# A change to a kernel

A Trainium2 kernel in Tile for eight cores. Each change is traced through the code before it is run; then its result is given, and at the end why.

## The inputs

From the reference program:

~~~python
kernel_name = 'mk_flamingo_gated_d1_seqx_r8_244991'
~~~

The reference program's inputs, by name, type and shape, before any split over the cores:

~~~text
x: bfloat16 [2, 512, 128]
ctx_768: bfloat16 [2, 154, 96]
g_xattn: bfloat16 [1]
g_ffn: bfloat16 [1]
L0_xattn_Wq: bfloat16 [128, 128]
L0_xattn_bq: bfloat16 [128]
L0_xattn_Wk: bfloat16 [96, 128]
L0_xattn_bk: bfloat16 [128]
L0_xattn_Wv: bfloat16 [96, 128]
L0_xattn_bv: bfloat16 [128]
L0_xattn_Wo: bfloat16 [128, 128]
L0_xattn_bo: bfloat16 [128]
L0_ffn_gate_w: bfloat16 [128, 8]
L0_ffn_w1: bfloat16 [8, 128, 512]
L0_ffn_b1: bfloat16 [8, 512]
L0_ffn_w2: bfloat16 [8, 512, 128]
L0_ffn_b2: bfloat16 [8, 128]
~~~

## The kernel

This version passes the check below.

~~~python
import numpy as np
import ml_dtypes
from concourse import mybir
BF = mybir.dt.bfloat16
F16 = mybir.dt.float16
F32 = mybir.dt.float32
AF = mybir.ActivationFunctionType
OP = mybir.AluOpType
AX = mybir.AxisListType
def input_shard_spec():
    return {
        "x": ("core_a", ("core_b", "hbm"), None),
        "ctx_768": ("core_a", None, None),
    }
def _consts():
    c = np.zeros((128, 404), np.float32)
    c[:, 0:128] = np.eye(128)
    c[:, 128:256] = np.eye(128) - 1.0 / 128
    p = np.arange(128)
    for j in range(4):
        c[:, 256 + j] = ((p // 8) % 4) == j
    for h in range(16):
        c[:, 260 + h] = (p // 8) == h
    c[:, 276:404] = 1.0
    return c.astype(ml_dtypes.bfloat16)
def kernel(tc, ins, outs):
    nc = tc.nc
    out = outs[0]
    pe, dve, act, pool = nc.tensor, nc.vector, nc.scalar, nc.gpsimd
    const_d = nc.inline_tensor(_consts(), name="const_pack")
    with tc.sbuf_pool(name="sb", bufs=1) as sb, tc.psum_pool(name="ps", bufs=1) as ps:
        def S(shape, dt, name):
            return sb.tile(shape, dt, name=name)
        def P(shape, dt, name, bank):
            return ps.tile(shape, dt, name=name, offset=bank * 2048)
        cst = S([128, 404], BF, "cst")
        x_s = S([128, 128], BF, "x_s")
        c_s = S([128, 96], BF, "c_s")
        c_r = S([32, 96], BF, "c_r")
        wk = S([97, 128], BF, "wk")
        wv = S([97, 128], BF, "wv")
        wq = S([128, 128], BF, "wq")
        wo = S([128, 128], BF, "wo")
        bq = S([128, 1], BF, "bq")
        bo = S([128, 1], BF, "bo")
        gw = S([128, 8], BF, "gw")
        g2 = S([128, 2], BF, "g2")
        w1 = S([128, 8, 512], BF, "w1")
        w2 = S([128, 8, 4, 128], BF, "w2")
        b1z = S([128, 512], BF, "b1z")
        b2z = S([128, 128], BF, "b2z")
        ctx = ins["ctx_768"]
        nc.sync.dma_start(out=x_s[:], in_=ins["x"][0, :, :])
        nc.scalar.dma_start(out=cst[:], in_=const_d[:, :])
        nc.sync.dma_start(out=c_s[:], in_=ctx[0, 0:128, :])
        nc.scalar.dma_start(out=c_r[0:26, :], in_=ctx[0, 128:154, :])
        nc.sync.dma_start(out=wk[0:96, :], in_=ins["L0_xattn_Wk"][:, :])
        nc.scalar.dma_start(out=wq[:], in_=ins["L0_xattn_Wq"][:, :])
        nc.sync.dma_start(out=wk[96:97, :], in_=ins["L0_xattn_bk"][:].unsqueeze(0))
        nc.scalar.dma_start(out=bq[:], in_=ins["L0_xattn_bq"][:].unsqueeze(1))
        nc.sync.dma_start(out=wv[0:96, :], in_=ins["L0_xattn_Wv"][:, :])
        nc.scalar.dma_start(out=wo[:], in_=ins["L0_xattn_Wo"][:, :])
        nc.sync.dma_start(out=wv[96:97, :], in_=ins["L0_xattn_bv"][:].unsqueeze(0))
        act.preload_act_table_set("natural_log_exp_and_others")
        pool.memset(b1z[:], 0.0)
        pool.memset(b2z[:], 0.0)
        nc.gpsimd.dma_start(out=g2[:, 0:1], in_=ins["g_xattn"][:].unsqueeze(0).to_broadcast([128, 1]))
        nc.gpsimd.dma_start(out=g2[:, 1:2], in_=ins["g_ffn"][:].unsqueeze(0).to_broadcast([128, 1]))
        nc.gpsimd.dma_start(out=gw[:], in_=ins["L0_ffn_gate_w"][:, :])
        nc.gpsimd.dma_start(out=bo[:], in_=ins["L0_xattn_bo"][:].unsqueeze(1))
        w1_d = ins["L0_ffn_w1"].rearrange("e d h -> d e h")
        w2_d = ins["L0_ffn_w2"].rearrange("e (p c) d -> p e (c d)", c=4)
        for i in range(2):
            nc.sync.dma_start(out=w1[:, 4 * i : 4 * i + 4, :], in_=w1_d[:, 4 * i : 4 * i + 4, :])
        for i in range(2):
            nc.sync.dma_start(out=w2[:, 4 * i : 4 * i + 4, :, :].rearrange("p e c d -> p e (c d)"), in_=w2_d[:, 4 * i : 4 * i + 4, :])
        nc.gpsimd.dma_start(out=b1z[0:8, :], in_=ins["L0_ffn_b1"][:, :])
        nc.gpsimd.dma_start(out=b2z[0:8, :], in_=ins["L0_ffn_b2"][:, :])
        ident = cst[:, 0:128]
        cmat = cst[:, 128:256]
        ones = cst[:, 276:404]
        cT = S([97, 256], BF, "cT")
        dve.memset(cT[:], 0.0)
        dve.memset(cT[96:97, 0:128], 1.0)
        dve.memset(cT[96:97, 128:256].rearrange("p (g k) -> p g k", g=4)[:, :, 0:26], 1.0)
        Rl = S([128, 4, 128], F16, "Rl")
        pool.memset(Rl[:], 0.0)
        Vm = S([128, 4, 160], F16, "Vm")
        pool.memset(Vm[:], 0.0)
        Vr = S([128, 544], F16, "Vr")
        pool.memset(Vr[:], 0.0)
        OM = S([128, 160], F16, "OM")
        dve.memset(OM[:], 0.0)
        dve.memset(OM[:].rearrange("p (j f) -> p j f", f=40)[:, :, 0:8], 1.0)
        OR = S([128, 544], F16, "OR")
        dve.memset(OR[:], 0.0)
        for g in range(4):
            dve.memset(OR[32 * g : 32 * g + 26, :].rearrange("p (c f) -> p c f", f=136)[:, :, 32 * g : 32 * g + 8], 1.0)
        OH = S([128, 128], F16, "OH")
        pool.memset(OH[:], 0.0)
        p_xT = P([128, 128], BF, "p_xT", 0)
        pe.transpose(p_xT[:], x_s[:], ident)
        xT = S([128, 128], BF, "xT")
        dve.tensor_copy(xT[:], p_xT[:])
        st1 = S([128, 6], F32, "st1")
        ag1 = S([128, 2], F32, "ag1")
        dve.bn_stats(st1[:], x_s[:])
        dve.bn_aggr(ag1[:], st1[:])
        eps = S([128, 1], F32, "eps")
        pool.memset(eps[:], 1e-5)
        ln1 = S([128, 1], F32, "ln1")
        rs1 = S([128, 1], F32, "rs1")
        act.activation(ln1[:], ag1[:, 1:2], AF.Ln, bias=eps[:])
        act.activation(rs1[:], ln1[:], AF.Exp, scale=-0.5)
        p_W = P([128, 128], F32, "p_W", 5)
        pe.matmul(p_W[:], lhsT=cmat, rhs=wq[:])
        wqc = S([128, 128], F16, "wqc")
        act.activation(wqc[:], p_W[:], AF.Copy)
        p_XW = P([128, 128], F32, "p_XW", 3)
        pe.matmul(p_XW[:], lhsT=xT[:], rhs=wqc[:])
        XW = S([128, 128], F16, "XW")
        act.activation(XW[:], p_XW[:], AF.Copy)
        dg1 = S([128, 128], F16, "dg1")
        dve.tensor_scalar(dg1[:], ident, rs1[:], None, OP.mult)
        p_Q = P([128, 128], F32, "p_Q", 5)
        pe.matmul(p_Q[:], lhsT=XW[:], rhs=dg1[:])
        QT = S([128, 128], F16, "QT")
        dve.tensor_scalar(QT[:], p_Q[:], bq[:], None, OP.add)
        p_cT = P([96, 160], BF, "p_cT", 1)
        pe.transpose(p_cT[:, 0:128], c_s[:], ident)
        pe.transpose(p_cT[:, 128:154], c_r[0:26, :], cst[0:26, 0:26])
        act.activation(cT[0:96, 0:128], p_cT[:, 0:128], AF.Copy)
        dve.tensor_copy(
            cT[0:96, 128:256].rearrange("p (g k) -> p g k", g=4)[:, :, 0:26],
            p_cT[:, 128:154].unsqueeze(1).to_broadcast([96, 4, 26]),
        )
        p_K = P([128, 160], F32, "p_K", 2)
        pe.matmul(p_K[:], lhsT=wk[:], rhs=cT[:, 0:160])
        Km = S([128, 4, 160], F16, "Km")
        maskf = S([128, 4], F32, "maskf")
        pool.tensor_copy(maskf[:], cst[:, 256:260])
        for j in range(4):
            if j % 2 == 0:
                dve.tensor_scalar(Km[:, j, :], p_K[:], maskf[:, j : j + 1], None, OP.mult)
            else:
                act.activation(Km[:, j, :], p_K[:], AF.Copy, scale=maskf[:, j : j + 1])
        for g in range(4):
            s = slice(32 * g, 32 * g + 32)
            pool.tensor_copy(Rl[s, :, 32 * g : 32 * g + 32], Km[s, :, 128:160])
        p_V = P([128, 256], F32, "p_V", 4)
        pe.matmul(p_V[:, 0:128], lhsT=cT[:, 0:128], rhs=wv[:])
        pe.matmul(p_V[:, 128:256], lhsT=cT[:, 128:256], rhs=wv[:])
        dve.tensor_copy(
            Vm[:].rearrange("p q (j f) -> p q j f", f=40)[:, :, :, 0:8],
            p_V[:, 0:128].rearrange("p (q j d) -> p q j d", q=4, j=4),
        )
        for g in range(4):
            s = slice(32 * g, 32 * g + 32)
            o = Vr[s, :].rearrange("p (c f) -> p c f", f=136)[:, :, 32 * g : 32 * g + 8]
            i = p_V[s, 128 + 32 * g : 160 + 32 * g].rearrange("p (c d) -> p c d", c=4)
            dve.tensor_copy(o, i)
        ga = S([128, 2], F32, "ga")
        gsn = S([128, 2], F32, "gsn")
        gt = S([128, 2], F32, "gt")
        dve.scalar_tensor_tensor(ga[:], g2[:], -1.0, g2[:], OP.mult, OP.max)
        dve.tensor_scalar(gsn[:], g2[:], 0.0, 2.0, OP.is_ge, OP.mult)
        ge = S([128, 2], F32, "ge")
        act.activation(ge[:], ga[:], AF.Exp, scale=-2.0)
        gd = S([128, 2], F32, "gd")
        gr = S([128, 2], F32, "gr")
        gn = S([128, 2], F32, "gn")
        dve.tensor_scalar(gd[:], ge[:], 1.0, None, OP.add)
        dve.reciprocal(gr[:], gd[:])
        dve.tensor_scalar(gn[:], ge[:], -1.0, 1.0, OP.mult, OP.add)
        dve.scalar_tensor_tensor(gn[:], gsn[:], -1.0, gn[:], OP.add, OP.mult)
        dve.tensor_tensor(gt[:], gn[:], gr[:], OP.mult)
        M = S([128, 264], F16, "M")
        pool.tensor_copy(M[:, 0:128], cmat)
        pool.tensor_copy(M[:, 136:264], ident)
        p_g = P([128, 8], F32, "p_g", 7)
        pe.matmul(p_g[:], lhsT=cmat, rhs=gw[:])
        dve.tensor_copy(M[:, 128:136], p_g[:])
        p_oT = P([128, 128], BF, "p_oT", 6)
        pe.transpose(p_oT[:], wo[:], ident)
        woT = S([128, 128], BF, "woT")
        dve.tensor_copy(woT[:], p_oT[:])
        p_wm = P([128, 264], F32, "p_wm", 6)
        pe.matmul(p_wm[:], lhsT=woT[:], rhs=M[:])
        WoM = S([128, 264], F16, "WoM")
        dve.tensor_scalar(WoM[:], p_wm[:], gt[:, 0:1], None, OP.mult)
        p_bo = P([1, 264], F32, "p_bo", 7)
        pe.matmul(p_bo[:], lhsT=bo[:], rhs=M[:])
        boM = S([1, 264], F16, "boM")
        dve.tensor_scalar(boM[:], p_bo[:], gt[0:1, 0:1], None, OP.mult)
        p_S = P([128, 4, 512], F32, "p_S", 0)
        for j in range(4):
            for q in range(4):
                s = slice(32 * q, 32 * q + 32)
                pe.matmul(p_S[:, q, 128 * j : 128 * j + 128], lhsT=Km[s, j, 0:128], rhs=QT[s, :])
        p_R = P([128, 4, 128], F32, "p_R", 4)
        for c in range(4):
            pe.matmul(p_R[:, c, :], lhsT=Rl[:, c, :], rhs=QT[:])
        Pm = S([128, 4, 4, 128], BF, "Pm")
        Pr = S([128, 4, 128], BF, "Pr")
        p_O = P([128, 128], F32, "p_O", 5)
        p_Z = P([128, 128], F32, "p_Z", 7)
        sc = float(8 ** -0.5)
        for j in (0, 1, 4, 2, 3):
            if j < 4:
                act.activation(Pm[:, j, :, :], p_S[:, :, 128 * j : 128 * j + 128], AF.Exp, scale=sc)
                for q in range(4):
                    s = slice(32 * q, 32 * q + 32)
                    kw = dict(start=j == 0, stop=j == 3, skip_group_check=True)
                    pe.matmul(p_O[s, :], lhsT=Vm[:, q, 32 * j : 32 * j + 32], rhs=Pm[:, j, q, :], **kw)
                for q in range(4):
                    s = slice(32 * q, 32 * q + 32)
                    kw = dict(start=j == 0, stop=j == 3, skip_group_check=True)
                    pe.matmul(p_Z[s, :], lhsT=OM[:, 32 * j : 32 * j + 32], rhs=Pm[:, j, q, :], **kw)
            else:
                act.activation(Pr[:], p_R[:], AF.Exp, scale=sc)
                for c in range(4):
                    kw = dict(start=False, stop=False, skip_group_check=True)
                    pe.matmul(p_O[:], lhsT=Vr[:, 128 * c : 128 * c + 128], rhs=Pr[:, c, :], **kw)
                    pe.matmul(p_Z[:], lhsT=OR[:, 128 * c : 128 * c + 128], rhs=Pr[:, c, :], **kw)
        rZ = S([128, 128], F32, "rZ")
        oT = S([128, 128], F16, "oT")
        dve.reciprocal(rZ[:], p_Z[:])
        dve.tensor_tensor(oT[:], p_O[:], rZ[:], OP.mult)
        p_X = P([128, 264], F32, "p_X", 6)
        pe.matmul(p_X[:], lhsT=xT[:], rhs=M[:], start=True, stop=False)
        pe.matmul(p_X[:], lhsT=cst[0:1, 276:404], rhs=boM[:], start=False, stop=False)
        pe.matmul(p_X[:], lhsT=oT[:], rhs=WoM[:], start=False, stop=True)
        sq = S([128, 128], F32, "sq")
        ssq = S([128, 1], F32, "ssq")
        ln2 = S([128, 1], F32, "ln2")
        rs2 = S([128, 1], F32, "rs2")
        act.activation(sq[:], p_X[:, 0:128], AF.Square, accum_out=ssq[:])
        act.activation(ln2[:], ssq[:], AF.Ln, scale=1.0 / 128, bias=eps[:])
        act.activation(rs2[:], ln2[:], AF.Exp, scale=-0.5)
        act.preload_act_table_set("gelu_and_others")
        mx = S([128, 1], F32, "mx")
        dve.tensor_reduce(mx[:], p_X[:, 128:136], AX.X, OP.max)
        oh32 = S([128, 8], F32, "oh32")
        dve.tensor_scalar(oh32[:], p_X[:, 128:136], mx[:], None, OP.is_equal)
        dve.tensor_copy(OH[:, 0:8], oh32[:])
        dg = S([128, 8, 128], F16, "dg")
        for e in range(8):
            if e % 4 == 3:
                pool.tensor_scalar(dg[:, e, :], ident, oh32[:, e : e + 1], None, OP.mult)
            else:
                dve.tensor_scalar(dg[:, e, :], ident, oh32[:, e : e + 1], None, OP.mult)
        xn = S([128, 128], F16, "xn")
        dve.tensor_scalar(xn[:], p_X[:, 0:128], rs2[:], None, OP.mult)
        p_oh = P([128, 128], F32, "p_oh", 5)
        pe.matmul(p_oh[:], lhsT=OH[:], rhs=ident)
        ohT = S([128, 128], F16, "ohT")
        act.activation(ohT[:], p_oh[:], AF.Copy)
        xm = S([128, 8, 128], F16, "xm")
        for i in range(2):
            p_m = P([128, 4, 128], F32, f"p_m{i}", i)
            pe.matmul(p_m[:], lhsT=xn[:], rhs=dg[:, 4 * i : 4 * i + 4, :])
            if i == 0:
                dve.tensor_copy(xm[:, 0:4, :], p_m[:])
            else:
                act.activation(xm[:, 4:8, :], p_m[:], AF.Copy)
        hx = S([128, 1], F32, "hx")
        hr = S([128, 1], F32, "hr")
        dve.tensor_scalar(hr[:], rs2[:], 0.5, None, OP.mult)
        dve.scalar_tensor_tensor(hx[:], mx[:], -1.0, hr[:], OP.mult, OP.mult)
        th = S([128, 8], F32, "th")
        act.activation(th[:], p_X[:, 128:136], AF.Tanh, scale=hr[:], bias=hx[:])
        td = S([128, 8], F32, "td")
        tr = S([128, 8], F32, "tr")
        te = S([128, 8], F32, "te")
        ts = S([128, 1], F32, "ts")
        tw = S([128, 1], F32, "tw")
        Gs = S([128, 8], F32, "Gs")
        sg = S([128, 1], F32, "sg")
        dve.tensor_scalar(td[:], th[:], -1.0, 1.0, OP.mult, OP.add)
        dve.reciprocal(tr[:], td[:])
        dve.scalar_tensor_tensor(te[:], th[:], 1.0, tr[:], OP.add, OP.mult)
        dve.tensor_reduce(ts[:], te[:], AX.X, OP.add)
        dve.reciprocal(tw[:], ts[:])
        dve.tensor_tensor(sg[:], tw[:], gt[:, 1:2], OP.mult)
        dve.tensor_scalar(Gs[:], oh32[:], sg[:], None, OP.mult)
        x1 = S([128, 128], F32, "x1")
        act.activation(x1[:], p_X[:, 136:264], AF.Copy)
        h = S([128, 4, 128], BF, "h")
        b1v = b1z[:].rearrange("p (m c) -> p m c", c=4)
        for c in range(4):
            p_h = P([128, 128], F32, f"p_h{c}", 2 + (c % 2))
            pe.matmul(p_h[:], lhsT=b1v[:, :, c], rhs=ohT[:], start=True, stop=False)
            for e in range(8):
                w1v = w1[:, e, :].rearrange("p (m c) -> p m c", c=4)
                pe.matmul(p_h[:], lhsT=w1v[:, :, c], rhs=xm[:, e, :], start=False, stop=e == 7)
            act.activation(h[:, c, :], p_h[:], AF.Gelu)
        p_B = P([128, 128], F32, "p_B", 4)
        pe.matmul(p_B[:], lhsT=ohT[:], rhs=b2z[:])
        acc = S([128, 128], F32, "acc0")
        dve.scalar_tensor_tensor(acc[:], p_B[:], sg[:], x1[:], OP.mult, OP.add)
        mine = S([128, 128], BF, "mine")
        for e in range(8):
            p_Y = P([128, 128], F32, f"p_Y{e}", (0, 1, 5, 7)[e % 4])
            for c in range(4):
                pe.matmul(p_Y[:], lhsT=h[:, c, :], rhs=w2[:, e, c, :], start=c == 0, stop=c == 3)
            nacc = mine if e == 7 else S([128, 128], F32, f"acc{e + 1}")
            dve.scalar_tensor_tensor(nacc[:], p_Y[:], Gs[:, e : e + 1], acc[:], OP.mult, OP.add)
            acc = nacc
        every = S([128, 1024], BF, "every")
        with tc.collective(replica_groups=[list(range(8))], shared_outs=[every[:]], sems=1) as cc:
            (recv,) = cc.sems
            cc.remote_dma_broadcast_einops(every[:], mine[:], remote_sem=recv, repeat="R (p f) d -> S (R p) (f d)", sizes={"f": 8})
            cc.wait_inc(recv, 16, acquire=[every[:]])
        nc.sync.dma_start(out=out[:, :, :].flatten().rearrange("(p f) -> p f", p=128), in_=every[:])
~~~

## The check

Each version is built for the chip and then run in the instruction-level simulator with its race detector on. The run must end, and the outputs must be finite and agree with the reference within bounds. A version can fail by a data race, a semaphore race, a deadlock, NaN or inf, wrong values, a read of memory that it has not written, or a refusal by the build. The simulator fills memory that was never written with NaN and refuses most reads of bytes that still belong to an earlier tile. Tile gives a tile its slot at its first write; tiles of one tag take their slots in the order in which the code first writes them, while other ready work may be reordered; a deadlock over slots is found when the kernel is built.

## Change 1, to the kernel above

~~~diff
--- before.py
+++ after.py
@@ -1,9 +1,8 @@
-import numpy as np
-import ml_dtypes
 from concourse import mybir
 BF = mybir.dt.bfloat16
 F16 = mybir.dt.float16
 F32 = mybir.dt.float32
+I32 = mybir.dt.int32
 AF = mybir.ActivationFunctionType
 OP = mybir.AluOpType
 AX = mybir.AxisListType
@@ -12,31 +11,20 @@
         "x": ("core_a", ("core_b", "hbm"), None),
         "ctx_768": ("core_a", None, None),
     }
-def _consts():
-    c = np.zeros((128, 404), np.float32)
-    c[:, 0:128] = np.eye(128)
-    c[:, 128:256] = np.eye(128) - 1.0 / 128
-    p = np.arange(128)
-    for j in range(4):
-        c[:, 256 + j] = ((p // 8) % 4) == j
-    for h in range(16):
-        c[:, 260 + h] = (p // 8) == h
-    c[:, 276:404] = 1.0
-    return c.astype(ml_dtypes.bfloat16)
 def kernel(tc, ins, outs):
     nc = tc.nc
     out = outs[0]
     pe, dve, act, pool = nc.tensor, nc.vector, nc.scalar, nc.gpsimd
-    const_d = nc.inline_tensor(_consts(), name="const_pack")
     with tc.sbuf_pool(name="sb", bufs=1) as sb, tc.psum_pool(name="ps", bufs=1) as ps:
         def S(shape, dt, name):
             return sb.tile(shape, dt, name=name)
-        def P(shape, dt, name, bank):
-            return ps.tile(shape, dt, name=name, offset=bank * 2048)
-        cst = S([128, 404], BF, "cst")
+        def P(shape, dt, name, bank, off=0):
+            return ps.tile(shape, dt, name=name, offset=bank * 2048 + off)
+        ident = S([128, 128], BF, "ident")
+        onesb = S([128, 128], BF, "onesb")
+        cmat = S([128, 128], BF, "cmat")
         x_s = S([128, 128], BF, "x_s")
-        c_s = S([128, 96], BF, "c_s")
-        c_r = S([32, 96], BF, "c_r")
+        c_s = S([77, 192], BF, "c_s")
         wk = S([97, 128], BF, "wk")
         wv = S([97, 128], BF, "wv")
         wq = S([128, 128], BF, "wq")
@@ -49,46 +37,43 @@
         w2 = S([128, 8, 4, 128], BF, "w2")
         b1z = S([128, 512], BF, "b1z")
         b2z = S([128, 128], BF, "b2z")
-        ctx = ins["ctx_768"]
+        dve.memset(onesb[:], 1.0)
+        dve.memset(b1z[:], 0.0)
+        dve.memset(b2z[:], 0.0)
+        act.preload_act_table_set("natural_log_exp_and_others")
         nc.sync.dma_start(out=x_s[:], in_=ins["x"][0, :, :])
-        nc.scalar.dma_start(out=cst[:], in_=const_d[:, :])
-        nc.sync.dma_start(out=c_s[:], in_=ctx[0, 0:128, :])
-        nc.scalar.dma_start(out=c_r[0:26, :], in_=ctx[0, 128:154, :])
+        nc.sync.dma_start(out=wq[:], in_=ins["L0_xattn_Wq"][:, :])
+        nc.sync.dma_start(out=c_s[:], in_=ins["ctx_768"][0, :, :].rearrange("(p t) d -> p (t d)", t=2))
         nc.sync.dma_start(out=wk[0:96, :], in_=ins["L0_xattn_Wk"][:, :])
-        nc.scalar.dma_start(out=wq[:], in_=ins["L0_xattn_Wq"][:, :])
-        nc.sync.dma_start(out=wk[96:97, :], in_=ins["L0_xattn_bk"][:].unsqueeze(0))
-        nc.scalar.dma_start(out=bq[:], in_=ins["L0_xattn_bq"][:].unsqueeze(1))
         nc.sync.dma_start(out=wv[0:96, :], in_=ins["L0_xattn_Wv"][:, :])
-        nc.scalar.dma_start(out=wo[:], in_=ins["L0_xattn_Wo"][:, :])
-        nc.sync.dma_start(out=wv[96:97, :], in_=ins["L0_xattn_bv"][:].unsqueeze(0))
-        act.preload_act_table_set("natural_log_exp_and_others")
-        pool.memset(b1z[:], 0.0)
-        pool.memset(b2z[:], 0.0)
-        nc.gpsimd.dma_start(out=g2[:, 0:1], in_=ins["g_xattn"][:].unsqueeze(0).to_broadcast([128, 1]))
-        nc.gpsimd.dma_start(out=g2[:, 1:2], in_=ins["g_ffn"][:].unsqueeze(0).to_broadcast([128, 1]))
-        nc.gpsimd.dma_start(out=gw[:], in_=ins["L0_ffn_gate_w"][:, :])
-        nc.gpsimd.dma_start(out=bo[:], in_=ins["L0_xattn_bo"][:].unsqueeze(1))
+        nc.sync.dma_start(out=wo[:], in_=ins["L0_xattn_Wo"][:, :])
         w1_d = ins["L0_ffn_w1"].rearrange("e d h -> d e h")
         w2_d = ins["L0_ffn_w2"].rearrange("e (p c) d -> p e (c d)", c=4)
         for i in range(2):
             nc.sync.dma_start(out=w1[:, 4 * i : 4 * i + 4, :], in_=w1_d[:, 4 * i : 4 * i + 4, :])
-        for i in range(2):
             nc.sync.dma_start(out=w2[:, 4 * i : 4 * i + 4, :, :].rearrange("p e c d -> p e (c d)"), in_=w2_d[:, 4 * i : 4 * i + 4, :])
-        nc.gpsimd.dma_start(out=b1z[0:8, :], in_=ins["L0_ffn_b1"][:, :])
-        nc.gpsimd.dma_start(out=b2z[0:8, :], in_=ins["L0_ffn_b2"][:, :])
-        ident = cst[:, 0:128]
-        cmat = cst[:, 128:256]
-        ones = cst[:, 276:404]
+        pool.dma_start(out=wk[96:97, :], in_=ins["L0_xattn_bk"][:].unsqueeze(0))
+        pool.affine_select(ident[:], onesb[:], pattern=[[-1, 128]], compare_op=OP.is_equal, fill=0.0, base=0, channel_multiplier=1)
+        pool.dma_start(out=bq[:], in_=ins["L0_xattn_bq"][:].unsqueeze(1))
+        pool.dma_start(out=wv[96:97, :], in_=ins["L0_xattn_bv"][:].unsqueeze(0))
+        pool.dma_start(out=g2[:, 0:1], in_=ins["g_xattn"][:].unsqueeze(0).to_broadcast([128, 1]))
+        pool.dma_start(out=g2[:, 1:2], in_=ins["g_ffn"][:].unsqueeze(0).to_broadcast([128, 1]))
+        pool.dma_start(out=gw[:], in_=ins["L0_ffn_gate_w"][:, :])
+        pool.dma_start(out=bo[:], in_=ins["L0_xattn_bo"][:].unsqueeze(1))
+        pool.dma_start(out=b1z[0:8, :], in_=ins["L0_ffn_b1"][:, :])
+        pool.dma_start(out=b2z[0:8, :], in_=ins["L0_ffn_b2"][:, :])
+        negb = S([128, 128], BF, "negb")
+        dve.memset(negb[:], -1.0)
         cT = S([97, 256], BF, "cT")
         dve.memset(cT[:], 0.0)
         dve.memset(cT[96:97, 0:128], 1.0)
         dve.memset(cT[96:97, 128:256].rearrange("p (g k) -> p g k", g=4)[:, :, 0:26], 1.0)
-        Rl = S([128, 4, 128], F16, "Rl")
-        pool.memset(Rl[:], 0.0)
+        Krd = S([128, 128], F16, "Krd")
+        dve.memset(Krd[:], 0.0)
         Vm = S([128, 4, 160], F16, "Vm")
-        pool.memset(Vm[:], 0.0)
+        dve.memset(Vm[:], 0.0)
         Vr = S([128, 544], F16, "Vr")
-        pool.memset(Vr[:], 0.0)
+        dve.memset(Vr[:], 0.0)
         OM = S([128, 160], F16, "OM")
         dve.memset(OM[:], 0.0)
         dve.memset(OM[:].rearrange("p (j f) -> p j f", f=40)[:, :, 0:8], 1.0)
@@ -96,57 +81,73 @@
         dve.memset(OR[:], 0.0)
         for g in range(4):
             dve.memset(OR[32 * g : 32 * g + 26, :].rearrange("p (c f) -> p c f", f=136)[:, :, 32 * g : 32 * g + 8], 1.0)
-        OH = S([128, 128], F16, "OH")
-        pool.memset(OH[:], 0.0)
+        GsP = S([128, 128], F16, "GsP")
+        dve.memset(GsP[:], 0.0)
+        dve.tensor_scalar(cmat[:], ident[:], -1.0 / 128, None, OP.add)
+        mask = S([128, 4], F32, "mask")
+        dve.tensor_reduce(mask[:], ident[:].rearrange("p (q j d) -> p j q d", q=4, j=4), AX.XY, OP.add)
+        def newton_rsqrt(var, name):
+            v = S([128, 1], F32, name + "v")
+            h = S([128, 1], F32, name + "h")
+            s = S([128, 1], I32, name + "s")
+            dve.tensor_scalar(v[:], var, 1e-5, None, OP.add)
+            dve.tensor_scalar(h[:], v[:], -0.5, None, OP.mult)
+            dve.tensor_scalar(s[:], v[:].bitcast(I32), 1, None, OP.logical_shift_right)
+            yi = S([128, 1], I32, name + "yi")
+            dve.tensor_scalar(yi[:], s[:], -1.0, float(0x5F3759DF), OP.mult, OP.add)
+            y = yi[:].bitcast(F32)
+            for k in range(3):
+                a = S([128, 1], F32, f"{name}a{k}")
+                n = S([128, 1], F32, f"{name}y{k}")
+                dve.scalar_tensor_tensor(a[:], y, h[:], y, OP.mult, OP.mult)
+                dve.scalar_tensor_tensor(n[:], a[:], 1.5, y, OP.add, OP.mult)
+                y = n[:]
+            return y
         p_xT = P([128, 128], BF, "p_xT", 0)
-        pe.transpose(p_xT[:], x_s[:], ident)
+        pe.transpose(p_xT[:], x_s[:], ident[:])
         xT = S([128, 128], BF, "xT")
-        dve.tensor_copy(xT[:], p_xT[:])
+        act.activation(xT[:], p_xT[:], AF.Copy)
         st1 = S([128, 6], F32, "st1")
         ag1 = S([128, 2], F32, "ag1")
         dve.bn_stats(st1[:], x_s[:])
         dve.bn_aggr(ag1[:], st1[:])
-        eps = S([128, 1], F32, "eps")
-        pool.memset(eps[:], 1e-5)
-        ln1 = S([128, 1], F32, "ln1")
-        rs1 = S([128, 1], F32, "rs1")
-        act.activation(ln1[:], ag1[:, 1:2], AF.Ln, bias=eps[:])
-        act.activation(rs1[:], ln1[:], AF.Exp, scale=-0.5)
-        p_W = P([128, 128], F32, "p_W", 5)
-        pe.matmul(p_W[:], lhsT=cmat, rhs=wq[:])
-        wqc = S([128, 128], F16, "wqc")
-        act.activation(wqc[:], p_W[:], AF.Copy)
+        p_cs = P([128, 128], F32, "p_cs", 5)
+        pe.matmul(p_cs[:], lhsT=negb[:], rhs=wq[:])
+        ncs = S([128, 128], F32, "ncs")
+        act.activation(ncs[:], p_cs[:], AF.Copy)
         p_XW = P([128, 128], F32, "p_XW", 3)
-        pe.matmul(p_XW[:], lhsT=xT[:], rhs=wqc[:])
+        pe.matmul(p_XW[:], lhsT=xT[:], rhs=wq[:])
         XW = S([128, 128], F16, "XW")
-        act.activation(XW[:], p_XW[:], AF.Copy)
+        dve.scalar_tensor_tensor(XW[:], ncs[:], ag1[:, 0:1], p_XW[:], OP.mult, OP.add)
+        rs1 = newton_rsqrt(ag1[:, 1:2], "r1")
         dg1 = S([128, 128], F16, "dg1")
-        dve.tensor_scalar(dg1[:], ident, rs1[:], None, OP.mult)
+        dve.tensor_scalar(dg1[:], ident[:], rs1, None, OP.mult)
         p_Q = P([128, 128], F32, "p_Q", 5)
         pe.matmul(p_Q[:], lhsT=XW[:], rhs=dg1[:])
-        QT = S([128, 128], F16, "QT")
-        dve.tensor_scalar(QT[:], p_Q[:], bq[:], None, OP.add)
+        QT = S([128, 4, 128], F16, "QT")
+        bqm = S([128, 4], F32, "bqm")
+        dve.tensor_scalar(bqm[:], mask[:], bq[:], None, OP.mult)
+        for j in range(4):
+            if j % 2 == 0:
+                dve.tensor_scalar(QT[:, j, :], p_Q[:], mask[:, j : j + 1], bqm[:, j : j + 1], OP.mult, OP.add)
+            else:
+                act.activation(QT[:, j, :], p_Q[:], AF.Identity, bias=bqm[:, j : j + 1], scale=mask[:, j : j + 1])
         p_cT = P([96, 160], BF, "p_cT", 1)
-        pe.transpose(p_cT[:, 0:128], c_s[:], ident)
-        pe.transpose(p_cT[:, 128:154], c_r[0:26, :], cst[0:26, 0:26])
-        act.activation(cT[0:96, 0:128], p_cT[:, 0:128], AF.Copy)
+        pe.transpose(p_cT[:, 0:77], c_s[:, 0:96], ident[0:77, 0:77])
+        pe.transpose(p_cT[:, 80:157], c_s[:, 96:192], ident[0:77, 0:77])
+        cTv = p_cT[:].rearrange("p (t k) -> p t k", t=2)
+        act.activation(cT[0:96, 0:128].rearrange("p (t k) -> p t k", t=2), cTv[:, :, 0:64], AF.Copy)
         dve.tensor_copy(
-            cT[0:96, 128:256].rearrange("p (g k) -> p g k", g=4)[:, :, 0:26],
-            p_cT[:, 128:154].unsqueeze(1).to_broadcast([96, 4, 26]),
+            cT[0:96, 128:256].rearrange("p (g k) -> p g k", g=4)[:, :, 0:26].rearrange("p g (t k) -> p g t k", t=2),
+            cTv[:, :, 64:77].unsqueeze(1).to_broadcast([96, 4, 2, 13]),
         )
         p_K = P([128, 160], F32, "p_K", 2)
         pe.matmul(p_K[:], lhsT=wk[:], rhs=cT[:, 0:160])
-        Km = S([128, 4, 160], F16, "Km")
-        maskf = S([128, 4], F32, "maskf")
-        pool.tensor_copy(maskf[:], cst[:, 256:260])
-        for j in range(4):
-            if j % 2 == 0:
-                dve.tensor_scalar(Km[:, j, :], p_K[:], maskf[:, j : j + 1], None, OP.mult)
-            else:
-                act.activation(Km[:, j, :], p_K[:], AF.Copy, scale=maskf[:, j : j + 1])
+        K = S([128, 128], F16, "K")
+        act.activation(K[:], p_K[:, 0:128], AF.Copy)
         for g in range(4):
             s = slice(32 * g, 32 * g + 32)
-            pool.tensor_copy(Rl[s, :, 32 * g : 32 * g + 32], Km[s, :, 128:160])
+            dve.tensor_copy(Krd[s, 32 * g : 32 * g + 32], p_K[s, 128:160])
         p_V = P([128, 256], F32, "p_V", 4)
         pe.matmul(p_V[:, 0:128], lhsT=cT[:, 0:128], rhs=wv[:])
         pe.matmul(p_V[:, 128:256], lhsT=cT[:, 128:256], rhs=wv[:])
@@ -159,6 +160,42 @@
             o = Vr[s, :].rearrange("p (c f) -> p c f", f=136)[:, :, 32 * g : 32 * g + 8]
             i = p_V[s, 128 + 32 * g : 160 + 32 * g].rearrange("p (c d) -> p c d", c=4)
             dve.tensor_copy(o, i)
+        p_S = P([128, 4, 512], F32, "p_S", 0)
+        for j in range(4):
+            for q in range(4):
+                s = slice(32 * q, 32 * q + 32)
+                pe.matmul(p_S[:, q, 128 * j : 128 * j + 128], lhsT=K[s, :], rhs=QT[s, j, :])
+        p_R = P([128, 4, 128], F32, "p_R", 4)
+        pe.matmul(p_R[:], lhsT=Krd[:], rhs=QT[:])
+        Pm = S([128, 4, 4, 128], BF, "Pm")
+        Pr = S([128, 4, 128], BF, "Pr")
+        p_O = P([128, 128], F32, "p_O", 5)
+        p_Z = P([128, 128], F32, "p_Z", 7)
+        sc = float(8 ** -0.5)
+        for j in (0, 1, 4, 2, 3):
+            if j < 4:
+                act.activation(Pm[:, j, :, :], p_S[:, :, 128 * j : 128 * j + 128], AF.Exp, scale=sc)
+                kw = dict(start=j == 0, stop=j == 3, skip_group_check=True)
+                for q in range(4):
+                    s = slice(32 * q, 32 * q + 32)
+                    pe.matmul(p_Z[s, :], lhsT=OM[:, 32 * j : 32 * j + 32], rhs=Pm[:, j, q, :], **kw)
+                for q in range(4):
+                    s = slice(32 * q, 32 * q + 32)
+                    pe.matmul(p_O[s, :], lhsT=Vm[:, q, 32 * j : 32 * j + 32], rhs=Pm[:, j, q, :], **kw)
+            else:
+                act.activation(Pr[:], p_R[:], AF.Exp, scale=sc)
+                kw = dict(start=False, stop=False, skip_group_check=True)
+                for c in range(4):
+                    pe.matmul(p_Z[:], lhsT=OR[:, 128 * c : 128 * c + 128], rhs=Pr[:, c, :], **kw)
+                    pe.matmul(p_O[:], lhsT=Vr[:, 128 * c : 128 * c + 128], rhs=Pr[:, c, :], **kw)
+        lnZ = S([128, 128], F32, "lnZ")
+        rZ = S([128, 128], F32, "rZ")
+        oT = S([128, 128], F16, "oT")
+        act.activation(lnZ[:], p_Z[:], AF.Ln)
+        last_exp = act.activation(rZ[:], lnZ[:], AF.Exp, scale=-1.0)
+        dve.tensor_tensor(oT[:], p_O[:], rZ[:], OP.mult)
+        with tc.issue_after(last_exp.ins):
+            act.preload_act_table_set("gelu_and_others")
         ga = S([128, 2], F32, "ga")
         gsn = S([128, 2], F32, "gsn")
         gt = S([128, 2], F32, "gt")
@@ -174,101 +211,50 @@
         dve.tensor_scalar(gn[:], ge[:], -1.0, 1.0, OP.mult, OP.add)
         dve.scalar_tensor_tensor(gn[:], gsn[:], -1.0, gn[:], OP.add, OP.mult)
         dve.tensor_tensor(gt[:], gn[:], gr[:], OP.mult)
-        M = S([128, 264], F16, "M")
-        pool.tensor_copy(M[:, 0:128], cmat)
-        pool.tensor_copy(M[:, 136:264], ident)
+        M = S([128, 136], F16, "M")
+        pool.tensor_copy(M[:, 8:136], ident[:])
         p_g = P([128, 8], F32, "p_g", 7)
-        pe.matmul(p_g[:], lhsT=cmat, rhs=gw[:])
-        dve.tensor_copy(M[:, 128:136], p_g[:])
+        pe.matmul(p_g[:], lhsT=cmat[:], rhs=gw[:])
+        dve.tensor_copy(M[:, 0:8], p_g[:])
         p_oT = P([128, 128], BF, "p_oT", 6)
-        pe.transpose(p_oT[:], wo[:], ident)
+        pe.transpose(p_oT[:], wo[:], ident[:])
         woT = S([128, 128], BF, "woT")
         dve.tensor_copy(woT[:], p_oT[:])
-        p_wm = P([128, 264], F32, "p_wm", 6)
+        p_wm = P([128, 136], F32, "p_wm", 6)
         pe.matmul(p_wm[:], lhsT=woT[:], rhs=M[:])
-        WoM = S([128, 264], F16, "WoM")
+        WoM = S([128, 136], F16, "WoM")
         dve.tensor_scalar(WoM[:], p_wm[:], gt[:, 0:1], None, OP.mult)
-        p_bo = P([1, 264], F32, "p_bo", 7)
+        p_bo = P([1, 136], F32, "p_bo", 7)
         pe.matmul(p_bo[:], lhsT=bo[:], rhs=M[:])
-        boM = S([1, 264], F16, "boM")
+        boM = S([1, 136], F16, "boM")
         dve.tensor_scalar(boM[:], p_bo[:], gt[0:1, 0:1], None, OP.mult)
-        p_S = P([128, 4, 512], F32, "p_S", 0)
-        for j in range(4):
-            for q in range(4):
-                s = slice(32 * q, 32 * q + 32)
-                pe.matmul(p_S[:, q, 128 * j : 128 * j + 128], lhsT=Km[s, j, 0:128], rhs=QT[s, :])
-        p_R = P([128, 4, 128], F32, "p_R", 4)
-        for c in range(4):
-            pe.matmul(p_R[:, c, :], lhsT=Rl[:, c, :], rhs=QT[:])
-        Pm = S([128, 4, 4, 128], BF, "Pm")
-        Pr = S([128, 4, 128], BF, "Pr")
-        p_O = P([128, 128], F32, "p_O", 5)
-        p_Z = P([128, 128], F32, "p_Z", 7)
-        sc = float(8 ** -0.5)
-        for j in (0, 1, 4, 2, 3):
-            if j < 4:
-                act.activation(Pm[:, j, :, :], p_S[:, :, 128 * j : 128 * j + 128], AF.Exp, scale=sc)
-                for q in range(4):
-                    s = slice(32 * q, 32 * q + 32)
-                    kw = dict(start=j == 0, stop=j == 3, skip_group_check=True)
-                    pe.matmul(p_O[s, :], lhsT=Vm[:, q, 32 * j : 32 * j + 32], rhs=Pm[:, j, q, :], **kw)
-                for q in range(4):
-                    s = slice(32 * q, 32 * q + 32)
-                    kw = dict(start=j == 0, stop=j == 3, skip_group_check=True)
-                    pe.matmul(p_Z[s, :], lhsT=OM[:, 32 * j : 32 * j + 32], rhs=Pm[:, j, q, :], **kw)
-            else:
-                act.activation(Pr[:], p_R[:], AF.Exp, scale=sc)
-                for c in range(4):
-                    kw = dict(start=False, stop=False, skip_group_check=True)
-                    pe.matmul(p_O[:], lhsT=Vr[:, 128 * c : 128 * c + 128], rhs=Pr[:, c, :], **kw)
-                    pe.matmul(p_Z[:], lhsT=OR[:, 128 * c : 128 * c + 128], rhs=Pr[:, c, :], **kw)
-        rZ = S([128, 128], F32, "rZ")
-        oT = S([128, 128], F16, "oT")
-        dve.reciprocal(rZ[:], p_Z[:])
-        dve.tensor_tensor(oT[:], p_O[:], rZ[:], OP.mult)
-        p_X = P([128, 264], F32, "p_X", 6)
+        p_X = P([128, 136], F32, "p_X", 6)
         pe.matmul(p_X[:], lhsT=xT[:], rhs=M[:], start=True, stop=False)
-        pe.matmul(p_X[:], lhsT=cst[0:1, 276:404], rhs=boM[:], start=False, stop=False)
+        pe.matmul(p_X[:], lhsT=onesb[0:1, :], rhs=boM[:], start=False, stop=False)
         pe.matmul(p_X[:], lhsT=oT[:], rhs=WoM[:], start=False, stop=True)
-        sq = S([128, 128], F32, "sq")
-        ssq = S([128, 1], F32, "ssq")
-        ln2 = S([128, 1], F32, "ln2")
-        rs2 = S([128, 1], F32, "rs2")
-        act.activation(sq[:], p_X[:, 0:128], AF.Square, accum_out=ssq[:])
-        act.activation(ln2[:], ssq[:], AF.Ln, scale=1.0 / 128, bias=eps[:])
-        act.activation(rs2[:], ln2[:], AF.Exp, scale=-0.5)
-        act.preload_act_table_set("gelu_and_others")
+        st2 = S([128, 6], F32, "st2")
+        ag2 = S([128, 2], F32, "ag2")
+        dve.bn_stats(st2[:], p_X[:, 8:136])
+        dve.bn_aggr(ag2[:], st2[:])
+        x1 = S([128, 128], F16, "x1")
+        dve.tensor_scalar(x1[:], p_X[:, 8:136], ag2[:, 0:1], None, OP.subtract)
+        rs2 = newton_rsqrt(ag2[:, 1:2], "r2")
+        dg2 = S([128, 128], F16, "dg2")
+        dve.tensor_scalar(dg2[:], ident[:], rs2, None, OP.mult)
+        p_n = P([128, 128], F32, "p_n", 7)
+        pe.matmul(p_n[:], lhsT=x1[:], rhs=dg2[:])
+        xnT = S([128, 128], F16, "xnT")
+        dve.tensor_copy(xnT[:], p_n[:])
         mx = S([128, 1], F32, "mx")
-        dve.tensor_reduce(mx[:], p_X[:, 128:136], AX.X, OP.max)
-        oh32 = S([128, 8], F32, "oh32")
-        dve.tensor_scalar(oh32[:], p_X[:, 128:136], mx[:], None, OP.is_equal)
-        dve.tensor_copy(OH[:, 0:8], oh32[:])
-        dg = S([128, 8, 128], F16, "dg")
-        for e in range(8):
-            if e % 4 == 3:
-                pool.tensor_scalar(dg[:, e, :], ident, oh32[:, e : e + 1], None, OP.mult)
-            else:
-                dve.tensor_scalar(dg[:, e, :], ident, oh32[:, e : e + 1], None, OP.mult)
-        xn = S([128, 128], F16, "xn")
-        dve.tensor_scalar(xn[:], p_X[:, 0:128], rs2[:], None, OP.mult)
-        p_oh = P([128, 128], F32, "p_oh", 5)
-        pe.matmul(p_oh[:], lhsT=OH[:], rhs=ident)
-        ohT = S([128, 128], F16, "ohT")
-        act.activation(ohT[:], p_oh[:], AF.Copy)
-        xm = S([128, 8, 128], F16, "xm")
-        for i in range(2):
-            p_m = P([128, 4, 128], F32, f"p_m{i}", i)
-            pe.matmul(p_m[:], lhsT=xn[:], rhs=dg[:, 4 * i : 4 * i + 4, :])
-            if i == 0:
-                dve.tensor_copy(xm[:, 0:4, :], p_m[:])
-            else:
-                act.activation(xm[:, 4:8, :], p_m[:], AF.Copy)
+        dve.tensor_reduce(mx[:], p_X[:, 0:8], AX.X, OP.max)
+        oh = S([128, 8], F32, "oh")
+        dve.tensor_scalar(oh[:], p_X[:, 0:8], mx[:], None, OP.is_equal)
         hx = S([128, 1], F32, "hx")
         hr = S([128, 1], F32, "hr")
-        dve.tensor_scalar(hr[:], rs2[:], 0.5, None, OP.mult)
+        dve.tensor_scalar(hr[:], rs2, 0.5, None, OP.mult)
         dve.scalar_tensor_tensor(hx[:], mx[:], -1.0, hr[:], OP.mult, OP.mult)
         th = S([128, 8], F32, "th")
-        act.activation(th[:], p_X[:, 128:136], AF.Tanh, scale=hr[:], bias=hx[:])
+        act.activation(th[:], p_X[:, 0:8], AF.Tanh, scale=hr[:], bias=hx[:])
         td = S([128, 8], F32, "td")
         tr = S([128, 8], F32, "tr")
         te = S([128, 8], F32, "te")
@@ -282,33 +268,41 @@
         dve.tensor_reduce(ts[:], te[:], AX.X, OP.add)
         dve.reciprocal(tw[:], ts[:])
         dve.tensor_tensor(sg[:], tw[:], gt[:, 1:2], OP.mult)
-        dve.tensor_scalar(Gs[:], oh32[:], sg[:], None, OP.mult)
-        x1 = S([128, 128], F32, "x1")
-        act.activation(x1[:], p_X[:, 136:264], AF.Copy)
-        h = S([128, 4, 128], BF, "h")
+        dve.tensor_scalar(Gs[:], oh[:], sg[:], None, OP.mult)
+        dve.tensor_copy(GsP[:, 0:8], Gs[:])
+        x1r = S([128, 128], F32, "x1r")
+        dve.tensor_copy(x1r[:], p_X[:, 8:136])
         b1v = b1z[:].rearrange("p (m c) -> p m c", c=4)
-        for c in range(4):
-            p_h = P([128, 128], F32, f"p_h{c}", 2 + (c % 2))
-            pe.matmul(p_h[:], lhsT=b1v[:, :, c], rhs=ohT[:], start=True, stop=False)
-            for e in range(8):
-                w1v = w1[:, e, :].rearrange("p (m c) -> p m c", c=4)
-                pe.matmul(p_h[:], lhsT=w1v[:, :, c], rhs=xm[:, e, :], start=False, stop=e == 7)
-            act.activation(h[:, c, :], p_h[:], AF.Gelu)
-        p_B = P([128, 128], F32, "p_B", 4)
-        pe.matmul(p_B[:], lhsT=ohT[:], rhs=b2z[:])
-        acc = S([128, 128], F32, "acc0")
-        dve.scalar_tensor_tensor(acc[:], p_B[:], sg[:], x1[:], OP.mult, OP.add)
-        mine = S([128, 128], BF, "mine")
+        acc = None
+        ybank = (5, 7, 6)
         for e in range(8):
-            p_Y = P([128, 128], F32, f"p_Y{e}", (0, 1, 5, 7)[e % 4])
+            p_h = P([128, 4, 128], F32, f"p_h{e}", e % 5)
+            w1v = w1[:, e, :].rearrange("p (m c) -> p m c", c=4)
+            sel = ident[:, e : e + 1].to_broadcast([128, 128])
+            for c in range(4):
+                pe.matmul(p_h[:, c, :], lhsT=b1v[:, :, c], rhs=sel, start=c == 0, stop=False, skip_group_check=True)
+            for c in range(4):
+                pe.matmul(p_h[:, c, :], lhsT=w1v[:, :, c], rhs=xnT[:], start=False, stop=c == 3, skip_group_check=True)
+            h = S([128, 4, 128], BF, f"h{e}")
+            act.activation(h[:], p_h[:], AF.Gelu)
+            if e == 0:
+                p_gt = P([128, 128], F32, "p_gt", 6)
+                pe.matmul(p_gt[:], lhsT=GsP[:], rhs=ident[:])
+                GsT = S([128, 128], F16, "GsT")
+                dve.tensor_copy(GsT[:], p_gt[:])
+                p_B = P([128, 128], F32, "p_B", 6)
+                pe.matmul(p_B[:], lhsT=GsT[:], rhs=b2z[:])
+                acc = S([128, 128], F32, "acc0")
+                dve.tensor_tensor(acc[:], p_B[:], x1r[:], OP.add)
+            p_Y = P([128, 128], F32, f"p_Y{e}", ybank[e % 3])
             for c in range(4):
                 pe.matmul(p_Y[:], lhsT=h[:, c, :], rhs=w2[:, e, c, :], start=c == 0, stop=c == 3)
-            nacc = mine if e == 7 else S([128, 128], F32, f"acc{e + 1}")
+            nacc = S([128, 128], BF, "mine") if e == 7 else S([128, 128], F32, f"acc{e + 1}")
             dve.scalar_tensor_tensor(nacc[:], p_Y[:], Gs[:, e : e + 1], acc[:], OP.mult, OP.add)
             acc = nacc
         every = S([128, 1024], BF, "every")
         with tc.collective(replica_groups=[list(range(8))], shared_outs=[every[:]], sems=1) as cc:
             (recv,) = cc.sems
-            cc.remote_dma_broadcast_einops(every[:], mine[:], remote_sem=recv, repeat="R (p f) d -> S (R p) (f d)", sizes={"f": 8})
+            cc.remote_dma_broadcast_einops(every[:], acc[:], remote_sem=recv, repeat="R (p f) d -> S (R p) (f d)", sizes={"f": 8})
             cc.wait_inc(recv, 16, acquire=[every[:]])
         nc.sync.dma_start(out=out[:, :, :].flatten().rearrange("(p f) -> p f", p=128), in_=every[:])
~~~

### Trace

1. The diff, in order.
- Header: `_consts`, numpy and the inline tensor go; `I32` is added; `P` gains `off=0`.
- Tiles `ident`, `onesb` and `cmat` replace `cst`; `c_s` becomes [77,192].
- Loads: sync takes the large ones, pool the small ones, with `affine_select` among them; the zero memsets move to dve.
- New `negb`, `Krd`, `GsP`, `mask` and `newton_rsqrt` appear.
- LN1: `p_cs` (bank 5), `ncs` and a fused `XW`.
- The head mask moves from K to `QT` [128,4,128]; context transposes change (bank 1); `K` and `Krd` come from bank 2.
- Attention moves ahead of the gate and Wo work; 1/Z becomes Ln then Exp; the gelu preload sits in `issue_after`.
- `M`, `WoM` and `p_X` shrink to 136 columns.
- LN2 uses bn_stats, Newton and `p_n` (bank 7).
- FFN: per-expert `p_h` in bank e%5, `p_Y` in banks 5, 7, 6, `p_gt` and `p_B` in bank 6. The collective sends `acc`.

2. Constants. `affine_select(... pattern=[[-1, 128]], base=0, channel_multiplier=1, is_equal, fill=0.0)` evaluates p - f and keeps the 1.0 of `onesb` where it is zero, so `ident` is the identity. `onesb` is written by dve first, a dependency through the tile. `cmat` = ident - 1/128 matches the old constant. `mask` splits 128 as q=4, j=4, d=8 and sums q and d, giving 1 where (p//8)%4 == j, as in columns 256:260. Its output is F32. Closed.

3. Who writes the loaded bytes? `wk[0:96]`, `wk[96:97]` and the same for `wv` cover 97 rows. `b1z` and `b2z` are zeroed whole before the DMAs into rows 0:8, a write after write on one tile. `bq`, `g2`, `gw`, `bo`, `wo`, `wq`, `w1` and `w2` all keep a load. No remaining line names `cst`, `eps`, `ones` or `Rl`.

4. Is Newton legal and accurate? `s` shifts the I32 view of v right by one. Then `yi` = -s + 0x5F3759DF runs in fp32, because the Trainium skill states that VectorE arithmetic is fp32 and exact only below 2^24. Near 1e9 the spacing is 64 or 128, a relative error of about 1e-5 in the guess, which is harmless. With h = -v/2, `a` = y*h*y and n = (a+1.5)*y, the proper step; three rounds bring a 3% error to fp32 level. Closed.

5. LN1. `negb` gives `ncs[t,ch]` = -sum_d wq[d,ch] on every row; `XW` = ncs*mean[t] + x·wq, the centred product. Only one tensor input is in PSUM. `dg1` scales by token in `p_Q` = XW.T @ dg1. The mean is `ag1[:, 0:1]`. Closed.

6. Head masking. `QT[:, j, :]` = Q*mask_j + bq*mask_j on dve (both scalars F32), and on act through Identity with pointer scale and bias. For j=0, q=0, `K[0:32,:]` against `QT[0:32,0,:]` keeps channels 0 to 7; for j=3, q=3 it keeps 120 to 127. So p_S holds head 4q+j, as before. Row tile q writes only bank q of p_S, so no two row tiles share a bank. Closed.

7. Context transposes. 77 partitions of two tokens: 154 rows. Outputs go to columns 0:77 and 80:157. Does an odd count spoil data? The Trainium skill's PSUM page says that an odd count zeroes the half-word after the last element: columns 77 and 157. Starts at bytes 0 and 160 are word aligned, so every real element lands at its place. `cTv` reads 0:64 and 64:77 of each 80, never 77 to 79. Main keys are 2*64=128, the rest 2*13=26. The order is permuted alike for K and V, so softmax sums are unchanged. The copy's shapes [96,4,2,13] agree.

8. Remainder. `Krd[s, 32g:32g+32]` = p_K[s,128:160], block diagonal. `p_R` = Krd.T @ QT has 512 fp32 columns, exactly bank 4. Row block g, slice c is head 4g+c. Padded keys score 0 and exp 1, but V and `OR` are zero there. Closed.

9. p_O and p_Z: j=0 starts every quadrant, then j=1, 4, 2, 3 accumulate; only the order of O and Z swaps. `OM[:, 32j:32j+32]` has its ones at 8j, and 4-byte results are positive, so Ln is finite. Exp(-lnZ) is 1/Z within table error.

10. Does the gelu preload break `ge`, an Exp written later in the code? The edge binds the preload behind `last_exp`; `ge` depends only on the small g2 load and can run earlier. Should it land later, a load is placed before an activation that needs one, so the loss would be time.

11. Gate. `M` columns 0:8 are cmat@gw and 8:136 ident; all p_X readers use 0:8 or 8:136. `x1` is centred, `dg2` scales it, and p_n = x1.T@dg2 is the normalised transpose. `x1r` keeps the uncentred residual. Closed.

12. p_h, e=0. Four bias matmuls to slices c=0..3 with start only at c=0. Does c=1 add to stale data? first_mm clears the bits of the whole 2 KiB bank, and p_h fills one bank across all four quadrants, so c=1..3 find clear bits and overwrite; the w1 matmuls then add. All four share the same inputs, and they are written in code order. `sel` picks b1 row e. e=4 uses bank 4, e=5 returns to bank 0 after h0, e=7 to bank 2. The hidden index 4m+c matches w2's (p c).

13. FFN combine. `p_gt` turns the zero-padded `GsP`, `GsT` times `b2z` gives the gated bias, and each p_Y is weighted by `Gs[:, e]`, zero for unchosen experts. So dense experts equal the old masking. At e=7 `acc` is the BF tile "mine".

14. Bank cycle? p_Y2 shares bank 6 with p_gt and p_B, and its reader needs acc2, which needs p_B. If p_Y2 took bank 6 first, a cycle would follow. p_Y2 needs h2, three 512-column Gelus after xnT. GsP needs one small Tanh and about nine small VectorE operations starting from the same rs2, and p_gt comes earlier in code. p_gt should go first. Other pairs (p_g/p_Z, p_bo/p_n, p_O/p_Y0) have readers that do not wait on the other.

15. The collective is unchanged but for the source. Space shrinks or grows little. The forecast is a pass; the riskiest access is the start=False write to `p_h[:, 1, :]`, closed by `start=c == 0` clearing the whole bank. The bank 6 ordering is the remaining doubt.

Verdict before the run: it passes the check (chance of passing: 80 in 100).

### Result

The version passed the check.

## Why change 1 passed

A near version read memory that it had not written, or went out of bounds:

~~~text
concourse.bass_interp.WorkerFailure: Worker process crashed during simulation: 1 (exit code 1), 2 (exit code 1), 3 (exit code 1), 4 (exit code 1), 5 (exit code 1), 7 (exit code 1)
Worker 1 raised RuntimeError: Attempt to read data for sbuf tensor onesb_101 (id: 7) accessed memory that's uninitialized
(The other workers' errors are in this exception's `raised`, and on stderr.)
~~~

From that version to this one:

~~~diff
--- before.py
+++ after.py
@@ -38,4 +38,7 @@
         b1z = S([128, 512], BF, "b1z")
         b2z = S([128, 128], BF, "b2z")
+        dve.memset(onesb[:], 1.0)
+        dve.memset(b1z[:], 0.0)
+        dve.memset(b2z[:], 0.0)
         act.preload_act_table_set("natural_log_exp_and_others")
         nc.sync.dma_start(out=x_s[:], in_=ins["x"][0, :, :])
@@ -60,5 +63,4 @@
         pool.dma_start(out=b1z[0:8, :], in_=ins["L0_ffn_b1"][:, :])
         pool.dma_start(out=b2z[0:8, :], in_=ins["L0_ffn_b2"][:, :])
-        dve.memset(onesb[:], 1.0)
         negb = S([128, 128], BF, "negb")
         dve.memset(negb[:], -1.0)
@@ -67,6 +69,4 @@
         dve.memset(cT[96:97, 0:128], 1.0)
         dve.memset(cT[96:97, 128:256].rearrange("p (g k) -> p g k", g=4)[:, :, 0:26], 1.0)
-        dve.memset(b1z[:], 0.0)
-        dve.memset(b2z[:], 0.0)
         Krd = S([128, 128], F16, "Krd")
         dve.memset(Krd[:], 0.0)
@@ -135,9 +135,10 @@
         p_cT = P([96, 160], BF, "p_cT", 1)
         pe.transpose(p_cT[:, 0:77], c_s[:, 0:96], ident[0:77, 0:77])
-        pe.transpose(p_cT[:, 77:154], c_s[:, 96:192], ident[0:77, 0:77])
-        act.activation(cT[0:96, 0:128], p_cT[:, 0:128], AF.Copy)
+        pe.transpose(p_cT[:, 80:157], c_s[:, 96:192], ident[0:77, 0:77])
+        cTv = p_cT[:].rearrange("p (t k) -> p t k", t=2)
+        act.activation(cT[0:96, 0:128].rearrange("p (t k) -> p t k", t=2), cTv[:, :, 0:64], AF.Copy)
         dve.tensor_copy(
-            cT[0:96, 128:256].rearrange("p (g k) -> p g k", g=4)[:, :, 0:26],
-            p_cT[:, 128:154].unsqueeze(1).to_broadcast([96, 4, 26]),
+            cT[0:96, 128:256].rearrange("p (g k) -> p g k", g=4)[:, :, 0:26].rearrange("p g (t k) -> p g t k", t=2),
+            cTv[:, :, 64:77].unsqueeze(1).to_broadcast([96, 4, 2, 13]),
         )
         p_K = P([128, 160], F32, "p_K", 2)
~~~

The easiest place to break is the source of the identity. `pool.affine_select(ident[:], onesb[:], ...)` reads `onesb`, and in this version `dve.memset(onesb[:], 1.0)` is written ahead of the loads and of that read. Tile derives dependencies from the accesses in code order, so the Pool read waits for the VectorE write.

The near version wrote the same memset after the Pool instructions. There the read had no earlier writer, and the memset became a later write that must follow it. The message names exactly this: `onesb_101` "accessed memory that's uninitialized". The rule comes from the message and the check, which fills unwritten memory with NaN; the ordering comes from Tile's tracking.

The same move puts `dve.memset(b1z[:], 0.0)` and `dve.memset(b2z[:], 0.0)` before `pool.dma_start(out=b1z[0:8, :], ...)` and its `b2z` partner. Written after the DMAs, they would have erased the biases; the crash came first, so that effect was not run.

Elsewhere the bias matmuls of `p_h` rest on `start=c == 0`: by the PSUM page, that clears the written bits of the whole 2 KiB bank on the quadrants written, so the slices c = 1 to 3 overwrite.

The trace in hindsight. The forecast was right. Step 2 decided the near version's point with "`onesb` is written by dve first", and step 3 closed the bias tiles with "zeroed whole before the DMAs". One count is loose: step 14 says "about nine small VectorE operations", but `hr`, `hx`, `td`, `tr`, `te`, `ts`, `tw`, `sg`, `Gs` and the copy into `GsP` are ten. Its claim that `p_gt` takes bank 6 ahead of `p_Y2` holds because `p_gt` is first written earlier in the code; the pass shows that the build found no cycle there. Step 14 gives a false reason for two of its other pairs: `p_n` is computed from `p_X`, which needs `boM` and so `p_bo`, and `p_Y0` needs `h0`, which goes back through `xnT` to `p_O`, so the later tile of each pair does wait on the earlier one and the data orders them. It also leaves out the pair `p_S` and `p_h0` in bank 0: the Gelu of `p_h0` needs `xnT` and so `p_S`, and `p_S` is written first in the code; the pass shows that the build found no cycle there either. Step 10's remark on the table load rested on unprinted placement. The bank 6 doubt left in step 15 is settled for this build.

To carry over. When a constant loaded from memory is replaced by one built on chip, or memsets are moved between engines, check that each fill stands in the code before the first instruction that reads the tile and before any DMA that overwrites part of it.
